# A change to a kernel

A Trainium2 kernel in raw Bass. Each change is traced through the code before it is run; then its result is given, and at the end why.

## The inputs

The reference program's inputs, by name, type and shape:

~~~text
x: float32 [1, 256, 512]
ctx_2048: float32 [1, 4096, 512]
L0_xattn_wq: float32 [512, 2048]
L0_xattn_wk: float32 [512, 512]
L0_xattn_wv: float32 [512, 512]
L0_xattn_wo: float32 [2048, 512]
L0_xattn_wk_ctx: float32 [512, 512]
L0_xattn_wv_ctx: float32 [512, 512]
L0_xattn_q_norm_w: float32 [128]
L0_xattn_k_norm_w: float32 [128]
L0_attn_W_in: float32 [2320, 512]
L0_attn_conv_w: float32 [1280, 4]
L0_attn_conv_b: float32 [1280]
L0_attn_dt_bias: float32 [16]
L0_attn_A_log: float32 [16]
L0_attn_D: float32 [16]
L0_attn_norm_weight: float32 [1024]
L0_attn_W_out: float32 [512, 1024]
L0_ffn_gate_w: float32 [512, 32]
L0_ffn_wg: float32 [32, 512, 192]
L0_ffn_wu: float32 [32, 512, 192]
L0_ffn_wd: float32 [32, 192, 512]
L0_ffn_sg: float32 [512, 384]
L0_ffn_su: float32 [512, 384]
L0_ffn_sd: float32 [384, 512]
~~~

## The kernel

This version passes the check below. Parts that the changes do not touch are left out, as marked.

~~~python
import numpy as np
import concourse.bass as bass
from concourse import mybir
F32 = mybir.dt.float32
F32R = mybir.dt.float32r
ALU = mybir.AluOpType
ACT = mybir.ActivationFunctionType
AX = mybir.AxisListType.X
P = 128
L, DM = 256, 512
TT = L // P
KD = DM // P
TC = 4096
NH, NKV, HD = 16, 4, 128
REP = NH // NKV
TK = TC + L
KTILES = TK // P
CH = 512
SCALE = 1.0 / float(np.sqrt(HD))
BATCH = 256
NBATCH = TC // BATCH
BT = BATCH // P
MASKED = -3.0e38
DI, NS, MH, MP = 1024, 128, 16, 64
DX = DI + 2 * NS
DCONV = 4
NCT = DX // P
DPROJ = 2 * DI + 2 * NS + MH
NE, FE, TOPK, FS = 32, 192, 6, 384
NFS = FS // P
NFT = NFS + NE * FE // P
class Line:
    def __init__(self, nc, ctx, name):
        self.sem = ctx.enter_context(nc.semaphore("done_" + name))
        self.count = 0
        self.steps = []
        self.waited = {}
    def wait(self, *tokens):
        for t in flat(tokens):
            sem, value = t
            if self.waited.get(id(sem), 0) < value:
                self.waited[id(sem)] = value
                self.steps.append(lambda e, s=sem, v=value: e.wait_ge(s, v))
    def put(self, issue, *tokens):
        self.wait(*tokens)
        self.steps.append(issue)
    def do(self, issue, *tokens):
        self.wait(*tokens)
        self.count += 1
        self.steps.append(lambda e: issue(e).then_inc(self.sem, 1))
        return (self.sem, self.count)
    def last(self):
        return (self.sem, self.count) if self.count else None
    def dma(self, out, in_, arrived, *tokens):
        self.wait(*tokens)
        arrived.count += 16
        self.steps.append(lambda e: e.dma_start(out, in_).then_inc(arrived.sem, 16))
        return (arrived.sem, arrived.count)
    def run(self, engine):
        for step in self.steps:
            step(engine)
class Arrival:
    def __init__(self, nc, ctx, name):
        self.sem = ctx.enter_context(nc.semaphore("dma_" + name))
        self.count = 0
def flat(tokens):
    for t in tokens:
        if t is None:
            continue
        if isinstance(t, list):
            yield from flat(t)
        else:
            yield t
class Region:
    def __init__(self, nc, base, size):
        self.nc, self.base, self.size, self.used = nc, base, size, 0
    def take(self, name, shape, dtype=F32, parts=P):
        n = 4 * int(np.prod(shape))
        n = (n + 31) // 32 * 32
        assert self.used + n <= self.size, (name, self.used, n, self.size)
        t = self.nc.alloc_sbuf_tensor_at(name, [parts, *shape], dtype, offset=self.base + self.used)
        self.used += n
        return t
    def again(self):
        return Region(self.nc, self.base, self.size)
def build_program(nc, t):
    from contextlib import ExitStack
    ctx = ExitStack()
    with ctx:
        PE, DVE, ACTE, POOL, SP = (Line(nc, ctx, n) for n in ("pe", "dve", "act", "pool", "sp"))
        def arrival(name):
            return Arrival(nc, ctx, name)
        base = (nc.sbuf_base + 31) // 32 * 32
# ... lines 94 to 99 left out
        bank = [ctx.enter_context(nc.psum_tensor(f"bank{i}", [P, 512], F32)) for i in range(8)]
        bank_free = [[] for _ in range(8)]
        k_spill = nc.dram_tensor("k_spill", (NKV, 2, HD, TK), F32).ap()
        v_spill = nc.dram_tensor("v_spill", (NKV, 2, P, KTILES, HD), F32).ap()
# ... lines 104 to 113 left out
        rstd = keep.take("rstd", [TT, 1])
        c0 = POOL.do(lambda e: e.memset(ident[:, :], 0.0))
        c1 = POOL.do(lambda e: e.memset(ones[:, :], 1.0))
        c2 = POOL.do(lambda e: e.memset(causal[:, 0:2 * P], 0.0))
        POOL.do(lambda e: e.memset(causal[:, 2 * P:], MASKED))
        c3 = POOL.do(lambda e: e.memset(power[:, :], -0.5))
        POOL.do(lambda e: e.affine_select(out=ident[:, :], in_=ident[:, :], compare_op=ALU.not_equal, fill=1.0,
                                          base=0, pattern=[[-1, P]], channel_multiplier=1), c0)
        POOL.do(lambda e: e.affine_select(out=upto[:, :], in_=ones[:, :], compare_op=ALU.is_ge, fill=0.0,
                                          base=0, pattern=[[1, P]], channel_multiplier=-1), c1)
        consts = POOL.do(lambda e: e.affine_select(out=causal[:, P:2 * P], in_=causal[:, P:2 * P], compare_op=ALU.is_ge,
                                                   fill=MASKED, base=0, pattern=[[-1, P]], channel_multiplier=1), c2)
        def layernorm(write_to, ready, eps, x):
            out = []
            for tt in range(TT):
                a = DVE.do(lambda e, tt=tt: e.bn_stats(stats[:, tt, :], x[:, tt, :]), ready)
                b = DVE.do(lambda e, tt=tt: e.bn_aggr(moments[:, tt, :], stats[:, tt, :]), a)
                c = DVE.do(lambda e, tt=tt: e.tensor_scalar(shifted[:, tt, :], moments[:, tt, 1:2], eps, None, ALU.add), b)
                d = POOL.do(lambda e, tt=tt: e.tensor_tensor(rstd[:, tt, :], shifted[:, tt, :], power[:, 0:1], ALU.pow), c, consts)
                out.append(DVE.do(lambda e, tt=tt: e.tensor_scalar(write_to[:, tt, :], x[:, tt, :], moments[:, tt, 0:1],
                                                                   rstd[:, tt, :], ALU.subtract, ALU.mult), d))
            return out
        def transposed(src, ready, copies):
# ... lines 137 to 147 left out
            return out
        front = Region(nc, region["k"].base, region["k"].size + region["v"].size)
        xn = Region(nc, front.base, 4096).take("xn", [TT, DM])
        squares = [front.take(f"squares{i}", [512]) for i in range(2)]
        normed = [front.take(f"normed{i}", [512]) for i in range(2)]
        turned = [front.take(f"turned{i}", [512]) for i in range(2)]
        w_raw = front.take("w_raw", [KD, 512])
        w_hl = [front.take(f"w_hl{i}", [2, KD, 512], F32R) for i in range(2)]
        w_raw_in = arrival("w_raw")
        xnT = front.take("xnT", [2, KD, L], F32R)
        rope_raw = front.take("rope_raw", [TT, 2, HD])
        w_norm = front.take("w_norm", [2, HD])
        rope = front.take("rope", [TT, 2, 2, HD])
        ssq = [front.take(f"ssq{i}", [4]) for i in range(2)]
        rs = [front.take(f"rs{i}", [4]) for i in range(2)]
        back = Region(nc, region["spare"].base, region["spare"].size + 2 * 34816 + region["pt"].size)
        w_ctx = [back.take("w_ctx_hi", [2, KD, 512], F32R), back.take("w_ctx_lo", [2, KD, 512], F32R)]
        NCR = 3
        ctx_raw = [back.take(f"ctx_raw{i}", [BT, KD, P]) for i in range(NCR)]
        ctx_in = [arrival(f"ctx{i}") for i in range(NCR)]
        ctx_hl = [back.take(f"ctx_hl{i}", [2, KD, P], F32R) for i in range(2)]
        k_sq = [back.take(f"k_sq{i}", [512]) for i in range(2)]
        k_normed = [back.take(f"k_normed{i}", [512]) for i in range(2)]
        k_ssq = [back.take(f"k_ssq{i}", [4]) for i in range(2)]
        k_rs = [back.take(f"k_rs{i}", [4]) for i in range(2)]
        k_w = back.take("k_w", [1])
        w_ctx_raw = Region(nc, back.base + back.used, 16384).take("w_ctx_raw", [2, KD, 512])
        k_stage = [back.take(f"k_stage{i}", [NKV, 2, BATCH], F32R) for i in range(2)]
        v_stage = [back.take(f"v_stage{i}", [NKV, 2, BT, HD], F32R) for i in range(2)]
        k_out = [arrival(f"k_spill{i}") for i in range(2)]
        v_out = [arrival(f"v_spill{i}") for i in range(2)]
        qreg = region["q"]
        qT = [qreg.take("qT_hi", [NH, L], F32R), qreg.take("qT_lo", [NH, L], F32R)]
        late = [Region(nc, qreg.base + j * 4 * NH * L + 4 * (NH // 2) * L, 4 * (NH // 2) * L) for j in range(2)]
        k_self = [late[0].take(f"k_self{j}", [NKV, L], F32R) for j in range(2)]
        v_self = [late[1].take(f"v_self{j}", [TT, DM], F32R) for j in range(2)]
        x_here = SP.dma(x_sb[:, :, :], t["x"], arrival("x"))
        w_ctx_in = [arrival(f"w_ctx{j}") for j in range(2)]
        ctx_loaded, ctx_read = {}, {}
        def load_ctx(b):
            if b < NBATCH:
                ctx_loaded[b] = SP.dma(ctx_raw[b % NCR][:, :, :, :], t["ctx"][:, b * BT:(b + 1) * BT], ctx_in[b % NCR],
                                       ctx_read.get(b - NCR))
        load_ctx(0)
        w_ctx_here = [SP.dma(w_ctx_raw[:, j], t["w_ctx"][:, j], w_ctx_in[j]) for j in range(2)]
        sides = [SP.dma(rope_raw[:, :, :, :], t["rope"], arrival("rope")),
                 SP.dma(w_norm[:, 0, :], t["q_norm_w"].partition_broadcast(P), arrival("qw")),
                 SP.dma(w_norm[:, 1, :], t["k_norm_w"].partition_broadcast(P), arrival("kw")),
                 SP.dma(k_w[:, :], t["k_norm_w"].rearrange("(p a) -> p a", a=1), arrival("kwc"))]
        NW = 6
        w_loaded, w_split, w_split_read = {}, {}, {}
        def load_w(c):
            if c < NW:
                w_loaded[c] = SP.dma(w_raw[:, :, :], t["w_qkv"][:, c], w_raw_in, w_split.get(c - 1))
        load_w(0)
        for b in range(1, NCR):
            load_ctx(b)
        def split(dst_hi, dst_lo, src, ready, free=None):
            hi = ACTE.do(lambda e: e.copy(dst_hi, src), ready, free)
            lo = DVE.do(lambda e: e.tensor_tensor(dst_lo, src, dst_hi, ALU.subtract), hi, free)
            return [hi, lo]
        def split_w(c):
            if c < NW:
                z = c % 2
                w_split[c] = split(w_hl[z][:, 0], w_hl[z][:, 1], w_raw[:, :, :], w_loaded[c], w_split_read.get(c - 2))
                load_w(c + 1)
        w_ctx_split = [split(w_ctx[0][:, j], w_ctx[1][:, j], w_ctx_raw[:, j], w_ctx_here[j]) for j in range(2)]
        xn_done = layernorm(xn, x_here, 1e-5, x_sb)
        def to_xnT(tt, src, ready):
            v = src[:, :].rearrange("p (k t) -> p k t", k=KD)
            return split(xnT[:, 0, :, tt * P:(tt + 1) * P], xnT[:, 1, :, tt * P:(tt + 1) * P], v, ready)
        H2 = HD // 2
        def rope_tables():
            for j in range(2):
                w = w_norm[:, j, :]
                for tt in range(TT):
                    POOL.do(lambda e, tt=tt, j=j, w=w: e.tensor_tensor(rope[:, tt, j, 0, :], rope_raw[:, tt, 0, :], w, ALU.mult), sides)
                    for a, b in ((0, H2), (H2, 0)):
                        done = POOL.do(lambda e, tt=tt, j=j, w=w, a=a, b=b: e.tensor_tensor(
                            rope[:, tt, j, 1, a:a + H2], rope_raw[:, tt, 1, a:a + H2], w[:, b:b + H2], ALU.mult), sides)
            return done
        def heads(ap):
            return ap.rearrange("p (h d) -> p h d", h=4)
        def per_head(ap, n=HD):
            return ap.unsqueeze(2).to_broadcast([P, 4, n])
        PROJ, TURN = 6, 7
        side_free = [[], []]
        q_done = [[] for _ in range(NH)]
        self_done, self_pending = {0: [], 1: []}, {}
        NSTEP = NW * TT
        def own_project(n):
            c, tt = n // TT, n % TT
            PE.wait(w_split[c], xnT_done[tt], bank_free[PROJ])
            for k in range(KD):
                for m, (a, w) in enumerate([(0, 0), (0, 1), (1, 0)]):
                    mm = lambda e, a=a, w=w, k=k, m=m: e.matmul(bank[PROJ][:, :], xnT[:, a, k, tt * P:(tt + 1) * P], w_hl[c % 2][:, w, k, :],
                                                                start=k == 0 and m == 0, stop=k == KD - 1 and m == 2)
                    proj = PE.do(mm) if k == KD - 1 and m == 2 else PE.put(mm)
            w_split_read[c] = proj
            return proj
        def own_rotate(n, proj):
            c, tt, z = n // TT, n % TT, n % 2
            if c == 1:
                got = split(v_self[0][:, tt, :], v_self[1][:, tt, :], bank[PROJ][:, :], proj)
                bank_free[PROJ] = got
                self_done[1] += got
# ... lines 254 to 257 left out
            s2 = DVE.do(lambda e: e.tensor_scalar(ssq[z][:, :], ssq[z][:, :], 1.0 / HD, 1e-6, ALU.mult, ALU.add), s1)
            s3 = POOL.do(lambda e: e.tensor_tensor(rs[z][:, :], ssq[z][:, :], power[:, 0:4], ALU.pow), s2)
            nm = DVE.do(lambda e: e.tensor_tensor(heads(normed[z][:, :]), heads(bank[PROJ][:, :]), per_head(rs[z][:, :]), ALU.mult), s3, free)
            bank_free[PROJ] = [nm]
# ... lines 262 to 270 left out
        def own_turn(n):
# ... lines 272 to 281 left out
            if c == 0:
                got = split(k_self[0][:, :, to], k_self[1][:, :, to], src, tp)
                self_done[0] += got
            else:
                h0 = 4 * (c - 2)
                got = split(qT[0][:, h0:h0 + 4, to], qT[1][:, h0:h0 + 4, to], src, tp, spilled[NBATCH] if h0 >= NH // 2 else None)
                for h in range(h0, h0 + 4):
                    q_done[h] += got
            bank_free[TURN] = got
        spilled = {}
        def spill(b, slot, k_ready, v_ready):
            spilled[b] = [
                SP.dma(k_spill[:, :, :, b * BATCH:(b + 1) * BATCH].rearrange("g l p t -> p g l t"), k_stage[slot][:, :, :, :].bitcast(F32), k_out[slot], k_ready),
                SP.dma(v_spill[:, :, :, b * BT:(b + 1) * BT, :].rearrange("g l p t d -> p g l (t d)"),
                       v_stage[slot][:, :, :, :, :].bitcast(F32).rearrange("p g l t d -> p g l (t d)"), v_out[slot], v_ready)]
            return spilled[b]
        def spill_self():
            b = NBATCH
            spilled[b] = []
            for j in range(2):
                spilled[b].append(SP.dma(k_spill[:, j, :, TC:TK].rearrange("g p t -> p g t"), k_self[j][:, :, :].bitcast(F32), arrival(f"k_self{j}"), self_done[0]))
                spilled[b] += [SP.dma(v_spill[:, j, :, b * BT + tt, :].rearrange("g p d -> p g d"),
                                      v_self[j][:, tt, :].bitcast(F32).rearrange("p (g d) -> p g d", g=NKV), arrival(f"v_self{j}{tt}"), self_done[1]) for tt in range(TT)]
        stage_free = [[], []]
        kT = Region(nc, region["k"].base, 34816).take("kT", [2, TK], F32R)
        vN = Region(nc, region["v"].base, 34816).take("vN", [2, KTILES, HD], F32R)
        PIECE = 1024
        NPIECE = -(-TK // PIECE)
        k_in = [arrival(f"k{i}") for i in range(NPIECE)]
        v_in = [arrival(f"v{i}") for i in range(NPIECE)]
        k_here, v_here = {}, {}
        def piece_batches(i):
            return [spilled[b] for b in range(i * PIECE // BATCH, min((i + 1) * PIECE, TK) // BATCH)]
        def load_k(g, i, free):
            lo, hi = i * PIECE, min((i + 1) * PIECE, TK)
            k_here[g, i] = SP.dma(kT[:, :, lo:hi].bitcast(F32), k_spill[g][:, :, lo:hi].rearrange("l p t -> p l t"), k_in[i], free, piece_batches(i))
        def load_v(g, i, free):
            lo, hi = i * PIECE // P, min((i + 1) * PIECE, TK) // P
            v_here[g, i] = SP.dma(vN[:, :, lo:hi, :].bitcast(F32).rearrange("p l t d -> p l (t d)"),
                                  v_spill[g][:, :, lo:hi, :].rearrange("l p t d -> p l (t d)"), v_in[i], free, piece_batches(i))
        NT = TC // P
        hl_free = [[], []]
        hl_done = {}
        work_free = [[], []]
        k_ready, v_ready = {}, {}
        pend = {}
        def split_ctx(i):
            b, s, z = i // BT, i % BT, i % 2
            src = ctx_raw[b % NCR][:, s]
            hi = ACTE.do(lambda e: e.copy(ctx_hl[z][:, 0], src), ctx_loaded[b], hl_free[z])
            lo = POOL.do(lambda e: e.tensor_tensor(ctx_hl[z][:, 1], src, ctx_hl[z][:, 0], ALU.subtract), hi, hl_free[z])
            hl_done[i] = [hi, lo]
            if s == BT - 1:
                ctx_read[b] = [hi, lo]
                load_ctx(b + NCR)
        def project(i):
            z = i % 2
            kb, vb = bank[z], bank[2 + z]
            PE.wait(hl_done[i], w_ctx_split, bank_free[z], bank_free[2 + z])
            order = [(0, 0), (0, 1), (1, 0)]
            for k in range(KD):
                for n, (a, w) in enumerate(order):
                    for j, dst in ((0, kb), (1, vb)):
                        mm = lambda e, a=a, w=w, j=j, dst=dst, k=k, n=n: e.matmul(
                            dst[:, :], ctx_hl[z][:, a, k, :], w_ctx[w][:, j, k, :],
                            start=k == 0 and n == 0, stop=k == KD - 1 and n == 2)
                        done = PE.do(mm) if k == KD - 1 and n == 2 else PE.put(mm)
            hl_free[z] = [done]
            return done
        def after(i, done):
            z, b, s = i % 2, i // BT, i % BT
            slot = b % 2
            free = work_free[z]
            sq = ACTE.do(lambda e: e.activation(k_sq[z][:, :], bank[z][:, :], ACT.Square), done, free)
            s1 = DVE.do(lambda e: e.reduce_sum(k_ssq[z][:, :], heads(k_sq[z][:, :]), AX), sq, free)
            s2 = DVE.do(lambda e: e.tensor_scalar(k_ssq[z][:, :], k_ssq[z][:, :], 1.0 / HD, 1e-6, ALU.mult, ALU.add), s1)
            s3 = POOL.do(lambda e: e.tensor_tensor(k_rs[z][:, :], k_ssq[z][:, :], power[:, 0:4], ALU.pow), s2, free)
            src = bank[2 + z][:, :].rearrange("p (g d) -> p g d", g=NKV)
            vs = split(v_stage[slot][:, :, 0, s, :], v_stage[slot][:, :, 1, s, :], src, done, stage_free[slot])
            bank_free[2 + z] = vs
            v_ready.setdefault(b, []).extend(vs)
            nm = DVE.do(lambda e: e.tensor_tensor(heads(k_normed[z][:, :]), heads(bank[z][:, :]), per_head(k_rs[z][:, :]), ALU.mult), s3, free)
            bank_free[z] = [nm]
            pend[i] = nm
        def turn(i):
            z, b, s = i % 2, i // BT, i % BT
            slot, tb = b % 2, 4 + i % 2
            PE.wait(pend[i], bank_free[tb])
            for g in range(NKV):
                tr = lambda e, g=g: e.transpose(bank[tb][:, g * P:(g + 1) * P], k_normed[z][:, g * HD:(g + 1) * HD], ident[:, :])
                tp = PE.do(tr) if g == NKV - 1 else PE.put(tr)
            work_free[z] = [tp]
            src = bank[tb][:, :].rearrange("p (g t) -> p g t", g=NKV)
            hi_at, lo_at = (k_stage[slot][:, :, j, s * P:(s + 1) * P] for j in range(2))
            hi = ACTE.do(lambda e: e.activation(hi_at, src, ACT.Copy, scale=k_w[:, 0:1]), tp, sides, stage_free[slot])
            lo = DVE.do(lambda e: e.scalar_tensor_tensor(out=lo_at, in0=src, scalar=k_w[:, 0:1], in1=hi_at, op0=ALU.mult, op1=ALU.subtract), hi)
            bank_free[tb] = [hi, lo]
            k_ready.setdefault(b, []).extend([hi, lo])
            if s == BT - 1:
                stage_free[slot] = spill(b, slot, k_ready[b], v_ready[b])
        FIRST_OWN = 2
        split_ctx(0)
        for i in range(NT):
            if i + 1 < NT:
                split_ctx(i + 1)
            done = project(i)
            if i == 0:
                xnT_done = transposed(xn, xn_done, to_xnT)
                rope_done = rope_tables()
            if i >= 1:
                turn(i - 1)
            after(i, done)
            n, half = divmod(i - FIRST_OWN, 2)
            if half == 0 and n % TT == 0 and n >= 0:
                if n == 0:
                    split_w(0)
                split_w(n // TT + 1)
            if 0 <= n < NSTEP:
                if half == 0:
                    own_rotate(n, own_project(n))
                else:
                    own_turn(n)
                    if n == 2 * TT - 1:
                        spill_self()
                    if n == NSTEP - 1:
                        stage1_done = [PE.last(), DVE.last(), ACTE.last(), POOL.last()]
        turn(NT - 1)
        for i in range(NPIECE):
            load_k(0, i, stage1_done)
            load_v(0, i, stage1_done)
        stage2_done = [PE.last(), DVE.last(), ACTE.last(), POOL.last(), spilled[NBATCH - 1], spilled[NBATCH - 2], spilled[NBATCH]]
        s_buf = [region["s01"].take(f"scores{i}", [TK]) for i in range(2)] + [region["s23"].take(f"scores{i}", [TK]) for i in range(2, 4)]
        NPT = 4
        sp = region["spare"]
        pT = [[reg.take(f"pT_hi{i}", [512], F32R), reg.take(f"pT_lo{i}", [512], F32R)] for i, reg in enumerate([region["pt"]] * 3 + [sp])]
        NCHK = TC // CH + 1
        chunk_max = [sp.take(f"chunk_max{i}", [NCHK]) for i in range(4)]
        row_max = [sp.take(f"row_max{i}", [1]) for i in range(4)]
        neg_max = [sp.take(f"neg_max{i}", [1]) for i in range(4)]
        NEXP = 4
        sums = [sp.take(f"sums{i}", [2, NEXP]) for i in range(2)]
        den = [sp.take(f"den{i}", [2, 1]) for i in range(2)]
        rden = [sp.take(f"rden{i}", [2, 1]) for i in range(2)]
        diag = [sp.take(f"diag{i}", [2, P]) for i in range(2)]
        rden_all = [sp.take(f"rden_all{i}", [2 * P]) for i in range(2)]
        outT = Region(nc, region["q"].base, 16384).take("outT", [NH, L])
        s_free = [list(stage2_done) for _ in range(4)]
        pt_free = [list(stage2_done) for _ in range(NPT)]
        small_free = [list(stage2_done) for _ in range(2)]
        maxed, expd, scored = {}, {}, {}
        pcount = [0]
        exp_parts = []
        def score(h, qt, c):
            r = 2 * (h % 2) + qt
            g = h // REP
            lo = c * CH
            n = CH if c < NCHK - 1 else L
            b = pcount[0] % 3
            pcount[0] += 1
            PE.wait(k_here[g, lo // PIECE], q_done[h], bank_free[b])
            for m, (a, w) in enumerate([(0, 0), (0, 1), (1, 0)]):
                mm = lambda e, a=a, w=w, m=m: e.matmul(bank[b][:, 0:n], qT[a][:, h, qt * P:(qt + 1) * P], kT[:, w, lo:lo + n],
                                                       start=m == 0, stop=m == 2)
                done = PE.do(mm) if m == 2 else PE.put(mm)
            scored[h, qt, c] = done
            if c < NCHK - 1:
                got = DVE.do(lambda e: e.tensor_scalar(s_buf[r][:, lo:lo + n], bank[b][:, 0:n], 1.0, None, ALU.mult, ALU.max,
                                                       accum_out=chunk_max[r][:, c:c + 1]), done, s_free[r])
            else:
                mask = causal[:, (1 - qt) * P:(3 - qt) * P]
                got = DVE.do(lambda e: e.tensor_tensor_reduce(out=s_buf[r][:, lo:lo + n], in0=bank[b][:, 0:n], in1=mask, scale=1.0,
                                                              scalar=MASKED, op0=ALU.add, op1=ALU.max,
                                                              accum_out=chunk_max[r][:, c:c + 1]), done, s_free[r])
            bank_free[b] = [got]
            maxed.setdefault((h, qt), []).append(got)
        def exponentials(h, qt):
            r, z = 2 * (h % 2) + qt, h % 2
            expd[h, qt] = []
            m1 = DVE.do(lambda e: e.reduce_max(row_max[r][:, :], chunk_max[r][:, :], AX), maxed[h, qt])
            m2 = DVE.do(lambda e: e.tensor_scalar(neg_max[r][:, :], row_max[r][:, :], -SCALE, None, ALU.mult), m1, s_free[r])
            step = 1024
            def part(i):
                lo, hi = i * step, (i + 1) * step if i < NEXP - 1 else TK
                expd[h, qt].append((hi, ACTE.do(lambda e: e.activation(
                    s_buf[r][:, lo:hi], s_buf[r][:, lo:hi], ACT.Exp, bias=neg_max[r][:, 0:1], scale=SCALE,
                    accum_out=sums[z][:, qt, i:i + 1]), m2, small_free[z])))
            exp_parts.extend(lambda i=i: part(i) for i in range(NEXP))
        def exp_of(h, qt, kt):
            return next(tok for hi, tok in expd[h, qt] if (kt + 1) * P <= hi)
        ptcount = [0]
        reads = {}
        def weigh(h, kk):
            z = h % 2
            n = ptcount[0]
            ptcount[0] += 1
            tb, ring = (3, 4, 7)[n % 3], pT[n % NPT]
            cols, at = [], 0
            PE.wait(bank_free[tb])
            for kt in (2 * kk, 2 * kk + 1):
                start = at
                for qt in range(2):
                    PE.wait(exp_of(h, qt, kt))
                    tr = lambda e, kt=kt, qt=qt, at=at: e.transpose(bank[tb][:, at:at + P], s_buf[2 * z + qt][:, kt * P:(kt + 1) * P], ident[:, :])
                    if kt == 2 * kk + 1 and qt == 1:
                        tp = PE.do(tr)
                    else:
                        PE.put(tr)
                    at += P
                cols.append((kt, start, at))
            hi = ACTE.do(lambda e: e.copy(ring[0][:, 0:at], bank[tb][:, 0:at]), tp, pt_free[n % NPT])
            lo = DVE.do(lambda e: e.tensor_tensor(ring[1][:, 0:at], bank[tb][:, 0:at], ring[0][:, 0:at], ALU.subtract), hi, pt_free[n % NPT])
            bank_free[tb] = [hi, lo]
            if kk == KTILES // 2 - 1:
                for qt in range(2):
                    s_free[2 * z + qt] = [tp]
            return lambda: accumulate(h, kk, cols, ring, n, hi, lo)
        def accumulate(h, kk, cols, ring, n, hi, lo):
# ... lines 499 to 503 left out
            for kt, a, b in cols:
                for m, (v, p) in enumerate([(0, 0), (0, 1), (1, 0)]):
                    last = kt == KTILES - 1 and m == 2
                    mm = lambda e, kt=kt, a=a, b=b, v=v, p=p, first=(kt == 0 and m == 0), last=last: e.matmul(
                        ob[:, L - (b - a):L], vN[:, v, kt, :], ring[p][:, a:b], start=first, stop=last)
                    done = PE.do(mm) if m == 2 and kt % 2 else PE.put(mm)
            pt_free[n % NPT] = [done]
            reads[h, kk] = done
        spread_done, inverted = {}, {}
        def invert_sums(h):
            z = h % 2
            r1 = DVE.do(lambda e: e.reduce_sum(den[z][:, :, 0], sums[z][:, :, :], AX), expd[h, 0][-1][1], expd[h, 1][-1][1])
            r2 = DVE.do(lambda e: e.reciprocal(rden[z][:, :, 0], den[z][:, :, 0]), r1, small_free[z])
            r3 = [DVE.do(lambda e, qt=qt: e.tensor_scalar(diag[z][:, qt, :], ident[:, :], rden[z][:, qt, 0:1], None, ALU.mult), r2) for qt in range(2)]
            inverted[h] = r3
        def spread_sums(h):
            z = h % 2
            b = pcount[0] % 3
            pcount[0] += 1
            r3 = inverted[h]
            spread = PE.do(lambda e: e.matmul(bank[b][:, 0:L], ones[:, :], diag[z][:, :, :].rearrange("p a b -> p (a b)"), start=True, stop=True), r3, bank_free[b])
            cp = ACTE.do(lambda e: e.copy(rden_all[z][:, :], bank[b][:, 0:L]), spread)
            bank_free[b] = [cp]
            spread_done[h] = cp
        def finish_head(h):
            z = h % 2
            o = DVE.do(lambda e: e.tensor_tensor(outT[:, h, :], bank[5 + z][:, 0:L], rden_all[z][:, :], ALU.mult), spread_done[h],
                       reads[h, KTILES // 2 - 1], [scored[h, qt, NCHK - 1] for qt in range(2)])
            bank_free[5 + z] = [o]
            small_free[z] = [o]
            return o
        NPAIR = KTILES // 2
        chunks = [(qt, c) for qt in range(2) for c in range(NCHK)]
        out_done = {}
        def score_some(h, todo, count):
            g = h // REP
            for _ in range(min(count, len(todo))):
                qt, c = todo.pop(0)
                score(h, qt, c)
                if c == NCHK - 1:
                    exponentials(h, qt)
                if h % REP == REP - 1 and qt == 1 and g + 1 < NKV:
                    if c % 2 == 1:
                        load_k(g + 1, c // 2, [scored[h, 1, c], scored[h, 0, c]])
                    elif c == NCHK - 1:
                        load_k(g + 1, c // 2, [scored[h, 1, c], scored[h, 0, c]])
        score_some(0, list(chunks), len(chunks))
        LAG = 2
        INVERT_AT, SPREAD_AT = 6, 12
        behind = []
        def oldest():
            h, kk, products = behind.pop(0)
            products()
            g = h // REP
            if h % REP == REP - 1 and g + 1 < NKV and (kk % 4 == 3 or kk == NPAIR - 1):
                load_v(g + 1, kk // 4, reads[h, kk])
            if kk == NPAIR - 1:
                out_done[h] = finish_head(h)
        while exp_parts:
            exp_parts.pop(0)()
        for h in range(NH):
            todo = list(chunks) if h + 1 < NH else []
            for kk in range(NPAIR):
                behind.append((h, kk, weigh(h, kk)))
                if exp_parts and kk > 0:
                    exp_parts.pop(0)()
                score_some(h + 1, todo, 2 if kk % 3 != 2 else 1)
                if len(behind) > LAG:
                    oldest()
                if kk == INVERT_AT:
                    invert_sums(h)
                if kk == SPREAD_AT:
                    spread_sums(h)
            while len(exp_parts) > 3:
                exp_parts.pop(0)()
            if h == NH - 1:
                while behind:
                    oldest()
            if h == NH - 2:
                wo_sb = Region(nc, region["k"].base, 34816).take("wo_sb", [NH, DM])
                in_a = [Region(nc, region["s01"].base, 34816)]
                w_z = in_a[0].take("w_z", [KD, DI])
                w_xa = in_a[0].take("w_xa", [KD, DI])
                w_xb = sp.take("w_xb", [KD, 2 * NS + MH])
                wo_here = SP.dma(wo_sb[:, :, :], t["wo"], arrival("wo"), [scored[NH - 1, q_, c_] for q_ in range(2) for c_ in (NCHK - 1,)])
                w_in_here = [SP.dma(w_xb[:, :, :], t["w_in"][:, :, 2 * DI:], arrival("w_xb"), stage2_done),
                             SP.dma(w_xa[:, :, :], t["w_in"][:, :, DI:2 * DI], arrival("w_xa"), s_free[0]),
                             SP.dma(w_z[:, :, :], t["w_in"][:, :, 0:DI], arrival("w_z"), s_free[0])]
        for tt in range(TT):
            b = tt
            PE.wait(wo_here, list(out_done.values()), bank_free[b])
            for h in range(NH):
                mm = lambda e, b=b, h=h, tt=tt: e.matmul(bank[b][:, :], outT[:, h, tt * P:(tt + 1) * P], wo_sb[:, h, :], start=h == 0, stop=h == NH - 1)
                done = PE.do(mm) if h == NH - 1 else PE.put(mm)
            got = DVE.do(lambda e, b=b, tt=tt: e.tensor_tensor(x_sb[:, tt, :], x_sb[:, tt, :], bank[b][:, :], ALU.add), done)
            bank_free[b] = [got]
        x1_done = got
        wo_read = done
        attn_done = [PE.last(), DVE.last(), ACTE.last(), POOL.last()]
        m23 = region["s23"].again()
        uT = m23.take("uT", [KD, L])
        PAD = DCONV - 1
# ... lines 606 to 613 left out
        state = mp.take("state", [DI])
        mq = Region(nc, region["q"].base + 24576, 8192)
        y = mq.take("y", [TT, DI])
        xD = Region(nc, region["s01"].base + 24576, 8192).take("xD", [TT, DI])
        xds = Region(nc, region["k"].base + 5 * 6144, 4096).take("xds", [DI])
        un = Region(nc, region["q"].base + 24576, 4096).take("un", [TT, DM])
# ... lines 620 to 642 left out
        NRAW, NHL = 5, 4
# ... lines 644 to 649 left out
        def load_e(j):
            if j < NFT:
                e_here[j] = SP.dma(e_raw[j % NRAW][:, :, :], t["experts"][j], e_in[j % NRAW], e_read.get(j - NRAW, wo_read))
# ... lines 653 to 655 left out
        def to_uT(tt, src, ready):
            return ACTE.do(lambda e: e.copy(uT[:, :, tt * P:(tt + 1) * P], src[:, :].rearrange("p (k t) -> p k t", k=KD)), ready, attn_done)
# ... lines 658 to 665 left out
        order = [8, 9, 0, 1, 2, 3, 4, 5, 6, 7]
# ... lines 667 to 780 left out
        bank_free[2] = [bn]
# ... lines 782 to 865 left out
        def to_fT(tt, src, ready):
            v = src[:, :].rearrange("p (k t) -> p k t", k=KD)
            sl = slice(tt * P, (tt + 1) * P)
            a = ACTE.do(lambda e: e.copy(fT[:, :, sl], v), ready, mamba_done)
            got = split(fT_hl[0][:, :, sl], fT_hl[1][:, :, sl], v, a)
            split_done.extend(got)
            return [a, *got]
        fT_done = transposed(fn, fn_done, to_fT)
        def split_e(j):
            src, dst = e_raw[j % NRAW], e_hl[j % NHL]
            free = hl_read.get(j - NHL, [in_read, wo_read] if j < NHL else None)
            hi = ACTE.do(lambda e: e.copy(dst[:, 0], src[:, :, :]), e_here[j], free)
            lo = DVE.do(lambda e: e.tensor_tensor(dst[:, 1], src[:, :, :], dst[:, 0], ALU.subtract), hi, free)
            e_split[j] = [hi, lo]
            e_read[j] = [hi, lo]
            load_e(j + NRAW)
        def up(j):
            b = j % 3
            w = e_hl[j % NHL]
            PE.wait(e_split[j], split_done, bank_free[b])
            for m in range(2):
                for k in range(KD):
                    for n, (a, x) in enumerate([(0, 0), (0, 1), (1, 0)]):
                        mm = lambda e, m=m, k=k, a=a, x=x, n=n: e.matmul(
                            bank[b][:, m * L:(m + 1) * L], w[:, a, m, k * P:(k + 1) * P], fT_hl[x][:, k, :],
                            start=k == 0 and n == 0, stop=k == KD - 1 and n == 2)
                        done = PE.do(mm) if m == 1 and k == KD - 1 and n == 2 else PE.put(mm)
            return done
# ... lines 894 to 949 left out
        bank_free[3] = [sg_]
        ctc = DVE.do(lambda e: e.tensor_copy(cT[:, :], bank[6][0:NE, 0:L]), ct_)
        bank_free[6] = [ctc]
        comb_ready, fc_free = {}, [[mamba_done], [mamba_done]]
        fc_in = [arrival(f"flat{i}") for i in range(2)]
        for q in range(NE // 4):
            z = q % 2
            row = SP.dma(flat_c[z][0:1, :].rearrange("o (e t) -> o e t", e=4), cT[4 * q:4 * q + 4, :], fc_in[z], ctc, fc_free[z])
            pbk = POOL.do(lambda e, q=q, z=z: e.partition_broadcast(comb[:, 4 * q:4 * q + 4, :].rearrange("p e t -> p (e t)"), flat_c[z][0:1, :]), row, mamba_done)
            fc_free[z] = [pbk]
            for e_ in range(4 * q, 4 * q + 4):
# ... lines 961 to 963 left out
        for j in range(NFT):
            if j >= 1 and j + 2 < NFT:
                split_e(j + 2)
            done = up(j)
# ... lines 968 to 973 left out
        for tt in range(TT):
            o = DVE.do(lambda e, tt=tt: e.tensor_tensor(o_sb[:, tt, :], x_sb[:, tt, :], bank[4 + tt][:, :], ALU.add), last, fT_done)
            outs.append(SP.dma(t["out"][:, tt], o_sb[:, tt, :], arrival(f"out{tt}"), o))
        SP.wait(outs, *spilled.values())
        block = ctx.enter_context(nc.Block())
        @block.tensor
        def _(e):
            PE.run(e)
        @block.vector
        def _(e):
            DVE.run(e)
        @block.scalar
        def _(e):
            ACTE.run(e)
        @block.gpsimd
        def _(e):
            POOL.run(e)
        @block.sync
        def _(e):
            SP.run(e)
def laid_out(i):
    def tiles(w):
        return w.reshape(-1, P, w.shape[-1]).transpose(1, 0, 2)
    a = {}
    a["x"] = i["x"][0].reshape(TT, P, DM).transpose(1, 0, 2)
    a["ctx"] = i["ctx_2048"][0].reshape(TC // P, P, KD, P).transpose(3, 0, 2, 1)
    wq = tiles(i["L0_xattn_wq"]).reshape(P, KD, 4, 512).transpose(0, 2, 1, 3)
    wk, wv = (tiles(i[n])[:, None] for n in ("L0_xattn_wk", "L0_xattn_wv"))
    a["w_qkv"] = np.concatenate([wk, wv, wq], 1)
    a["w_ctx"] = np.stack([tiles(i["L0_xattn_wk_ctx"]), tiles(i["L0_xattn_wv_ctx"])], 1)
    a["wo"] = tiles(i["L0_xattn_wo"])
    a["q_norm_w"], a["k_norm_w"] = i["L0_xattn_q_norm_w"], i["L0_xattn_k_norm_w"]
    a["w_in"] = tiles(i["L0_attn_W_in"].T)
    a["w_out"] = tiles(i["L0_attn_W_out"].T)
    a["conv_w"] = i["L0_attn_conv_w"].reshape(NCT, P, DCONV).transpose(1, 0, 2)
    a["conv_b"] = i["L0_attn_conv_b"].reshape(NCT, P).T
    a["norm_weight"] = i["L0_attn_norm_weight"].reshape(DI // P, P).T
    a["dt_bias"], a["a_log"], a["d"] = i["L0_attn_dt_bias"], i["L0_attn_A_log"], i["L0_attn_D"]
    a["gate_w"] = tiles(i["L0_ffn_gate_w"])
    def hidden(shared, experts):
        w = np.concatenate([shared[:, :], experts.transpose(1, 0, 2).reshape(DM, NE * FE)], 1)
        return w.reshape(KD, P, NFT, P).transpose(2, 1, 0, 3).reshape(NFT, P, 512)
    wd = np.concatenate([i["L0_ffn_sd"], i["L0_ffn_wd"].reshape(NE * FE, DM)], 0).reshape(NFT, P, DM)
    a["experts"] = np.stack([hidden(i["L0_ffn_sg"], i["L0_ffn_wg"]), hidden(i["L0_ffn_su"], i["L0_ffn_wu"]), wd], 2)
    inv_freq = (np.float32(1.0) / np.float32(10000.0) ** (np.arange(0, HD, 2, dtype=np.float32) / np.float32(HD))).astype(np.float32)
    freqs = np.outer(np.arange(L, dtype=np.float32), inv_freq).astype(np.float32)
    cos, sin = np.cos(freqs), np.sin(freqs)
    table = np.stack([np.concatenate([cos, cos], 1), np.concatenate([-sin, sin], 1)], 1).astype(np.float32)
    a["rope"] = table.reshape(TT, P, 2, HD).transpose(1, 0, 2, 3)
    return {k: np.ascontiguousarray(v) for k, v in a.items()}
def kernel(**inputs):
    import concourse.bacc as _bacc
# ... lines 1026 to 1029 left out
    for name, a in laid_out({k: np.asarray(v) for k, v in inputs.items()}).items():
        arrays[f"in_{name}"] = a
        tensors[name] = nc.dram_tensor(f"in_{name}", a.shape, _mybir.dt.from_np(a.dtype), kind="ExternalInput").ap()
    tensors["out"] = nc.dram_tensor("out_x", (P, TT, DM), F32, kind="ExternalOutput").ap()
    build_program(nc, tensors)
    r = _run(nc, [arrays], core_ids=[0])
    got = r.results[0]["out_x"]
    return np.ascontiguousarray(np.asarray(got).transpose(1, 0, 2).reshape(1, L, DM))
~~~

## The check

Each version is built for the chip and then run in the instruction-level simulator with its race detector on. The run must end, and the outputs must be finite and agree with the reference within bounds. A version can fail by a data race, a semaphore race, a deadlock, NaN or inf, wrong values, a read of memory that it has not written, or a refusal by the build. The simulator fills memory that was never written with NaN and refuses most reads of bytes that still belong to an earlier tile. The race detector takes semaphore waits and drains, with what follows from them, as order. Queue order serves between TensorE's matmuls and transposes, except in the row-tile case below; on another engine it does not order a compute instruction's write after an earlier compute instruction's read, whatever the distance. It also counts as data races, when nothing orders them, two engines on one PSUM bank and 32-partition quadrant, reads included; two matmuls from different row tiles of one tiling mode into one bank and quadrant; and two Pool instructions in which different Q7 cores both read or both write the same 16 partitions, the cores being counted from each operand's start partition. A wait on an engine's compute instruction covers its earlier compute instructions. Most reads of SBUF or PSUM bytes last written under another tensor's name are refused, padding included.

## Change 1, to the kernel above

~~~diff
--- before.py
+++ after.py
@@ -161,7 +161,7 @@
         ssq = [front.take(f"ssq{i}", [4]) for i in range(2)]
         rs = [front.take(f"rs{i}", [4]) for i in range(2)]
         back = Region(nc, region["spare"].base, region["spare"].size + 2 * 34816 + region["pt"].size)
-        w_ctx = [back.take("w_ctx_hi", [2, KD, 512], F32R), back.take("w_ctx_lo", [2, KD, 512], F32R)]
+        w_ctx = [back.take("w_ctx_hi", [KD, 2, 512], F32R), back.take("w_ctx_lo", [KD, 2, 512], F32R)]
         NCR = 3
         ctx_raw = [back.take(f"ctx_raw{i}", [BT, KD, P]) for i in range(NCR)]
         ctx_in = [arrival(f"ctx{i}") for i in range(NCR)]
@@ -171,7 +171,7 @@
         k_ssq = [back.take(f"k_ssq{i}", [4]) for i in range(2)]
         k_rs = [back.take(f"k_rs{i}", [4]) for i in range(2)]
         k_w = back.take("k_w", [1])
-        w_ctx_raw = Region(nc, back.base + back.used, 16384).take("w_ctx_raw", [2, KD, 512])
+        w_ctx_raw = Region(nc, back.base + back.used, 16384).take("w_ctx_raw", [KD, 2, 512])
         k_stage = [back.take(f"k_stage{i}", [NKV, 2, BATCH], F32R) for i in range(2)]
         v_stage = [back.take(f"v_stage{i}", [NKV, 2, BT, HD], F32R) for i in range(2)]
         k_out = [arrival(f"k_spill{i}") for i in range(2)]
@@ -182,14 +182,14 @@
         k_self = [late[0].take(f"k_self{j}", [NKV, L], F32R) for j in range(2)]
         v_self = [late[1].take(f"v_self{j}", [TT, DM], F32R) for j in range(2)]
         x_here = SP.dma(x_sb[:, :, :], t["x"], arrival("x"))
-        w_ctx_in = [arrival(f"w_ctx{j}") for j in range(2)]
+        w_ctx_in = [arrival(f"w_ctx{k}") for k in range(KD)]
         ctx_loaded, ctx_read = {}, {}
         def load_ctx(b):
             if b < NBATCH:
                 ctx_loaded[b] = SP.dma(ctx_raw[b % NCR][:, :, :, :], t["ctx"][:, b * BT:(b + 1) * BT], ctx_in[b % NCR],
                                        ctx_read.get(b - NCR))
         load_ctx(0)
-        w_ctx_here = [SP.dma(w_ctx_raw[:, j], t["w_ctx"][:, j], w_ctx_in[j]) for j in range(2)]
+        w_ctx_here = [SP.dma(w_ctx_raw[:, k], t["w_ctx"][:, k], w_ctx_in[k]) for k in range(KD)]
         sides = [SP.dma(rope_raw[:, :, :, :], t["rope"], arrival("rope")),
                  SP.dma(w_norm[:, 0, :], t["q_norm_w"].partition_broadcast(P), arrival("qw")),
                  SP.dma(w_norm[:, 1, :], t["k_norm_w"].partition_broadcast(P), arrival("kw")),
@@ -211,7 +211,23 @@
                 z = c % 2
                 w_split[c] = split(w_hl[z][:, 0], w_hl[z][:, 1], w_raw[:, :, :], w_loaded[c], w_split_read.get(c - 2))
                 load_w(c + 1)
-        w_ctx_split = [split(w_ctx[0][:, j], w_ctx[1][:, j], w_ctx_raw[:, j], w_ctx_here[j]) for j in range(2)]
+        NT = TC // P
+        hl_free = [[], []]
+        hl_done = {}
+        work_free = [[], []]
+        k_ready, v_ready = {}, {}
+        pend = {}
+        def split_ctx(i):
+            b, s, z = i // BT, i % BT, i % 2
+            src = ctx_raw[b % NCR][:, s]
+            hi = ACTE.do(lambda e: e.copy(ctx_hl[z][:, 0], src), ctx_loaded[b], hl_free[z])
+            lo = POOL.do(lambda e: e.tensor_tensor(ctx_hl[z][:, 1], src, ctx_hl[z][:, 0], ALU.subtract), hi, hl_free[z])
+            hl_done[i] = [hi, lo]
+            if s == BT - 1:
+                ctx_read[b] = [hi, lo]
+                load_ctx(b + NCR)
+        split_ctx(0)
+        w_ctx_split = [split(w_ctx[0][:, k], w_ctx[1][:, k], w_ctx_raw[:, k], w_ctx_here[k]) for k in range(KD)]
         xn_done = layernorm(xn, x_here, 1e-5, x_sb)
         def to_xnT(tt, src, ready):
             v = src[:, :].rearrange("p (k t) -> p k t", k=KD)
@@ -319,31 +335,17 @@
             lo, hi = i * PIECE // P, min((i + 1) * PIECE, TK) // P
             v_here[g, i] = SP.dma(vN[:, :, lo:hi, :].bitcast(F32).rearrange("p l t d -> p l (t d)"),
                                   v_spill[g][:, :, lo:hi, :].rearrange("l p t d -> p l (t d)"), v_in[i], free, piece_batches(i))
-        NT = TC // P
-        hl_free = [[], []]
-        hl_done = {}
-        work_free = [[], []]
-        k_ready, v_ready = {}, {}
-        pend = {}
-        def split_ctx(i):
-            b, s, z = i // BT, i % BT, i % 2
-            src = ctx_raw[b % NCR][:, s]
-            hi = ACTE.do(lambda e: e.copy(ctx_hl[z][:, 0], src), ctx_loaded[b], hl_free[z])
-            lo = POOL.do(lambda e: e.tensor_tensor(ctx_hl[z][:, 1], src, ctx_hl[z][:, 0], ALU.subtract), hi, hl_free[z])
-            hl_done[i] = [hi, lo]
-            if s == BT - 1:
-                ctx_read[b] = [hi, lo]
-                load_ctx(b + NCR)
         def project(i):
             z = i % 2
             kb, vb = bank[z], bank[2 + z]
-            PE.wait(hl_done[i], w_ctx_split, bank_free[z], bank_free[2 + z])
+            PE.wait(hl_done[i], bank_free[z], bank_free[2 + z])
             order = [(0, 0), (0, 1), (1, 0)]
             for k in range(KD):
+                PE.wait(w_ctx_split[k])
                 for n, (a, w) in enumerate(order):
                     for j, dst in ((0, kb), (1, vb)):
                         mm = lambda e, a=a, w=w, j=j, dst=dst, k=k, n=n: e.matmul(
-                            dst[:, :], ctx_hl[z][:, a, k, :], w_ctx[w][:, j, k, :],
+                            dst[:, :], ctx_hl[z][:, a, k, :], w_ctx[w][:, k, j, :],
                             start=k == 0 and n == 0, stop=k == KD - 1 and n == 2)
                         done = PE.do(mm) if k == KD - 1 and n == 2 else PE.put(mm)
             hl_free[z] = [done]
@@ -380,7 +382,6 @@
             if s == BT - 1:
                 stage_free[slot] = spill(b, slot, k_ready[b], v_ready[b])
         FIRST_OWN = 2
-        split_ctx(0)
         for i in range(NT):
             if i + 1 < NT:
                 split_ctx(i + 1)
@@ -392,9 +393,9 @@
                 turn(i - 1)
             after(i, done)
             n, half = divmod(i - FIRST_OWN, 2)
-            if half == 0 and n % TT == 0 and n >= 0:
-                if n == 0:
-                    split_w(0)
+            if i == 0:
+                split_w(0)
+            if half == 1 and n % TT == 0 and n >= 0:
                 split_w(n // TT + 1)
             if 0 <= n < NSTEP:
                 if half == 0:
@@ -405,10 +406,23 @@
                         spill_self()
                     if n == NSTEP - 1:
                         stage1_done = [PE.last(), DVE.last(), ACTE.last(), POOL.last()]
-        turn(NT - 1)
-        for i in range(NPIECE):
-            load_k(0, i, stage1_done)
-            load_v(0, i, stage1_done)
+            if n == NSTEP:
+                early = [(load, p) for load in (load_k, load_v) for p in range(NPIECE) if p != NPIECE - 2]
+            if n >= NSTEP:
+                for _ in range(2):
+                    if early and (i > NT - 2 or early[0][1] != NPIECE - 3):
+                        load, p = early.pop(0)
+                        load(0, p, stage1_done)
+        projected = done
+        pcount = [0]
+        def finish_projections():
+            turn(NT - 1)
+            while early:
+                load, p = early.pop(0)
+                load(0, p, stage1_done)
+            load_k(0, NPIECE - 2, stage1_done)
+            load_v(0, NPIECE - 2, stage1_done)
+        finish_projections()
         stage2_done = [PE.last(), DVE.last(), ACTE.last(), POOL.last(), spilled[NBATCH - 1], spilled[NBATCH - 2], spilled[NBATCH]]
         s_buf = [region["s01"].take(f"scores{i}", [TK]) for i in range(2)] + [region["s23"].take(f"scores{i}", [TK]) for i in range(2, 4)]
         NPT = 4
@@ -425,11 +439,10 @@
         diag = [sp.take(f"diag{i}", [2, P]) for i in range(2)]
         rden_all = [sp.take(f"rden_all{i}", [2 * P]) for i in range(2)]
         outT = Region(nc, region["q"].base, 16384).take("outT", [NH, L])
-        s_free = [list(stage2_done) for _ in range(4)]
+        s_free = [[projected], [projected], list(stage2_done), list(stage2_done)]
         pt_free = [list(stage2_done) for _ in range(NPT)]
-        small_free = [list(stage2_done) for _ in range(2)]
+        small_free = [[projected], [projected]]
         maxed, expd, scored = {}, {}, {}
-        pcount = [0]
         exp_parts = []
         def score(h, qt, c):
             r = 2 * (h % 2) + qt
@@ -547,7 +560,14 @@
                         load_k(g + 1, c // 2, [scored[h, 1, c], scored[h, 0, c]])
                     elif c == NCHK - 1:
                         load_k(g + 1, c // 2, [scored[h, 1, c], scored[h, 0, c]])
-        score_some(0, list(chunks), len(chunks))
+        late_c = [NCHK - 3, NCHK - 2]
+        first = [(qt, c) for qt in range(2) for c in range(NCHK) if c not in late_c] + [(qt, c) for qt in range(2) for c in late_c]
+        for qt, c in first:
+            score(0, qt, c)
+            if c == late_c[-1]:
+                exponentials(0, qt)
+        ahead = list(chunks)
+        score_some(1, ahead, 4)
         LAG = 2
         INVERT_AT, SPREAD_AT = 6, 12
         behind = []
@@ -562,7 +582,7 @@
         while exp_parts:
             exp_parts.pop(0)()
         for h in range(NH):
-            todo = list(chunks) if h + 1 < NH else []
+            todo = (ahead if h == 0 else list(chunks)) if h + 1 < NH else []
             for kk in range(NPAIR):
                 behind.append((h, kk, weigh(h, kk)))
                 if exp_parts and kk > 0:
@@ -1000,7 +1020,7 @@
     wq = tiles(i["L0_xattn_wq"]).reshape(P, KD, 4, 512).transpose(0, 2, 1, 3)
     wk, wv = (tiles(i[n])[:, None] for n in ("L0_xattn_wk", "L0_xattn_wv"))
     a["w_qkv"] = np.concatenate([wk, wv, wq], 1)
-    a["w_ctx"] = np.stack([tiles(i["L0_xattn_wk_ctx"]), tiles(i["L0_xattn_wv_ctx"])], 1)
+    a["w_ctx"] = np.stack([tiles(i["L0_xattn_wk_ctx"]), tiles(i["L0_xattn_wv_ctx"])], 2)
     a["wo"] = tiles(i["L0_xattn_wo"])
     a["q_norm_w"], a["k_norm_w"] = i["L0_xattn_q_norm_w"], i["L0_xattn_k_norm_w"]
     a["w_in"] = tiles(i["L0_attn_W_in"].T)
~~~

### Trace

1. Hunks in order.
- `w_ctx` becomes `[KD, 2, 512]` twice. `w_ctx_raw` gets the same shape.
- `w_ctx_in` has four semaphores, with one load per k.
- `split_ctx` and its dictionaries move up, `split_ctx(0)` is issued before the weight splits, and the splits run per k.
- `project` waits per k and indexes `[:, k, j, :]`.
- `split_w(0)` moves to i == 0, and later splits move to half == 1.
- Group 0 K/V loads move partly into the loop through a list `early`. The semaphores are `k_in`, `v_in` and the buffers `kT`, `vN`.
- `finish_projections` holds `turn(NT - 1)` and the remaining loads.
- `s_free[0]`, `s_free[1]` and `small_free` become `[projected]`.
- Head 0's scores are reordered, and four scores of head 1 run ahead (`ahead`).
- The host stack axis is 2.

2. Weights layout. `tiles` gives [128, 4, 512]. Stacking on axis 2 gives [128, 4, 2, 512], and `t["w_ctx"][:, k]` is [128, 2, 512], equal to `w_ctx_raw[:, k]`. `w_ctx[w][:, k, j, :]` picks K for j=0 and V for j=1, as `dst` expects. Sizes stay at 16384 bytes. The values close.

3. Is every slice waited on before the matmul reads it? `PE.wait(w_ctx_split[k])` precedes the six matmuls of that k and holds both the ACT and DVE tokens. `w_ctx_raw` is overlaid by `k_stage`, which starts at the same offset. The first write there, in turn(0), waits on `tp`, which follows all four k waits in project(0) on the PE. The overlay is ordered.

4. Moved `split_ctx(0)`. It uses `ctx_loaded[0]`, set by `load_ctx(0)` above it, and an empty `hl_free[0]`. At i=0 the loop issues `split_ctx(1)`, with s=1, which records `ctx_read[0]` and calls `load_ctx(3)`. Batches 1 and 2 were already loaded. No name is used before it is defined.

5. `split_w` timing. split_w(0) runs at i=0. For half == 1 and even n, i=3 gives split_w(1), i=7 gives split_w(2), i=11 gives split_w(3) and i=19 gives split_w(5). `own_project(2)` with c=1 runs at i=6, after i=3. split_w(2) needs `w_split_read[0]`, set by own_project(1) at i=4. split_w(3) needs `w_split_read[1]`, last set at i=8. Both slots are guarded by a token that already exists.

6. Early loads. NPIECE = ceil(4352/1024) = 5 and NSTEP = 6*2 = 12. `n, half = divmod(i - 2, 2)`. `stage1_done` is set at n=11, half=1, which is i=25. How often is `if n == NSTEP:` true? i=26 gives (12, 0) and i=27 gives (12, 1), so it is true twice. The line does not test `half`.
- i=26: `early` = [(k,0),(k,1),(k,2),(k,4),(v,0),(v,1),(v,2),(v,4)]. Two pops give load_k(0,0) and load_k(0,1). `k_in[0].count` = 16 and `k_in[1].count` = 16.
- i=27: the list is built afresh with (k,0) first. Two pops give load_k(0,0) and load_k(0,1) again. The counts become 32.
- i=28 to 30: the head is (k,2), piece 2 = NPIECE - 3, and i > 30 is false, so nothing is issued.
- i=31: k2 and k4. Afterwards v0, v1, v2, v4, then k3 and v3.

7. Does anything order the two loads of `kT[:, :, 0:1024]`? The wait tokens of both are `stage1_done` and `piece_batches(0)`, that is `spilled[0..3]`. At i=27 `Line.wait` finds all of them already in `waited` and appends nothing. `k_here[0, 0]` from i=26 is passed to no wait on SP. SP work issued in between: `split_ctx(28)` has s=0 and loads nothing, and turn(26) has s=0 and spills nothing. `split_w` has no call at n=12, half 1 that loads, since `c < NW` fails for 7. So the SP stream holds k0, k1, k0, k1 back to back.

8. Could queue order serve? The Trainium skill's DMA page says that two DMAs through the same engine are not ordered. Descriptors are pipelined, and the order the page offers is a wait on the first DMA's completion semaphore. The check also takes only waits and drains, with what follows from them, as order between two DMA writes. The two DMAs write the same bytes of `kT` on all 128 partitions, so this is an unordered write after write. The data is identical, which keeps values right but does not give order.

9. Do the semaphores give a further fault? The only printed waits on `k_in[0]` in group 0 use `k_here[0, 0]`, now value 32, which needs all increments of both DMAs. No wait for 16 is issued, so no consumer passes early. The finding is the overlapping write rather than the wait.

10. Are the early loads safe against `front`? `stage1_done` takes the last tokens of four engines at i=25, after own_turn(11), the last user of `front`. Piece 4 needs `spilled[16]`, made at n=3. No deadlock follows, because SP waits on work whose loads were issued before.

11. `s_free` by `projected`. Offsets in `back`: `w_ctx` ends at 32768, `ctx_raw` at 45056, `ctx_hl` at 53248, and `k_sq` follows. Taken tensors of `spare` sum to 13248 bytes, `w_xb` included. The region order is in left-out lines. If s01 follows `spare`, it ends near 50912, and everything below is read by PE or by splits that PE waited on. `small_free` covers `sums` and later tensors, all inside `w_ctx_hi`. With that order the token suffices; the order itself is not visible.

12. Score order. Head 0 runs c = 0..5, 8 for both rows, then 6 and 7. The exponentials fire at c=7, with nine `maxed` entries. `finish_head(0)` waits for `scored[0, qt, 8]`, no longer the last score, but `reads[0, 16]` is a later PE token and covers c=7. Head 1's four early scores use r=2 with `stage2_done`, and `todo = ahead` has 14 left. Banks 0 to 2 carry `bank_free` from after(30) and after(31). These close.

13. Weighing. The repeated loads at i=26 and i=27 are certain in the issued program: `if n == NSTEP:` rebuilds the list, and no wait separates the pairs. The s01 overlay rests on hidden lines and appears sound. The forecast is a data race between two DMA writes into `kT` pieces 0 and 1. The remaining doubt is whether the detector reports two writes issued from one DMA queue.

Verdict before the run: it fails with a data race (chance of passing: 14 in 100).

### Result

The version failed with a data race.

~~~text
RaceCondition: Single-core race (core 0)
WRITE(kT_104) without proper synchronization with prior op WRITE(kT_104) that updates dma_k0 to 16, but this WRITE only waited on dma_k0 >= 0. Both are SDMA packets (numbered per (queue, engine) ring, over the whole run, in the order their producers registered them): prior is packets on HWDGE queue of SP (qSPDynamicHW) engines 0,1,2,3,4,5,6,7,8,9,10,11,12,13,14,15 (#63 on engine 0); current is packets on HWDGE queue of SP (qSPDynamicHW) engines 0,1,2,3,4,5,6,7,8,9,10,11,12,13,14,15 (#65 on engine 0): same ring (engine 0), but no packet from #63 up to (not including) #65 carries DMB or WB, and  [cut]
Prior Instruction I-12813 :  SP DMACopy wait:S[dma_v_spill1]>=32 out=[dt.float32@kT_104_set:[[8704, 128], [4352, 2], [1, 1024]]] in=[dt.float32@k_spill_set:[[4352, 128], [557056, 2], [1, 1024]]] queue=qSPDynamicHW mode=Copy oob_is_err=True cce_op=AluOpType.bypass single_packet=False ant_dge_precooked=True  update:S[dma_k0]+=16
Current Instruction I-12823 :  SP DMACopy out=[dt.float32@kT_104_set:[[8704, 128], [4352, 2], [1, 1024]]] in=[dt.float32@k_spill_set:[[4352, 128], [557056, 2], [1, 1024]]] queue=qSPDynamicHW mode=Copy oob_is_err=True cce_op=AluOpType.bypass single_packet=False ant_dge_precooked=True  update:S[dma_k0]+=16
~~~

## Trying a fix

Steps 6 to 8 found this: I-12813 and I-12823, both writing `kT_104` and updating `dma_k0`, are packets #63 and #65 on engine 0; the later waited only for 0. The message is cut after "and". The list must be built once, so `if n == NSTEP:` needs a `half` test.

~~~diff
--- before.py
+++ after.py
@@ -407,5 +407,5 @@
                     if n == NSTEP - 1:
                         stage1_done = [PE.last(), DVE.last(), ACTE.last(), POOL.last()]
-            if n == NSTEP:
+            if n == NSTEP and half == 0:
                 early = [(load, p) for load in (load_k, load_v) for p in range(NPIECE) if p != NPIECE - 2]
             if n >= NSTEP:
~~~

The list is built only at i=26, which issues k0 and k1. At i=27 to 30 the head is k2 and stays; i=31 issues k2 and k4, and `finish_projections` issues the rest, so all ten loads occur once. Piece 3 still follows `spilled[15]`. No space or semaphore is added. The risk is a hidden second fault in the `[projected]` overlays, since the region order is likely but not printed. Chance of passing: 88 in 100.

The patched version passed the check.

The pass confirms that building `early` only at i = 26 removes the repeated loads; the patched version was not run on a chip. The patch cures the fault, adds no wait and gives up neither the early loads nor any other part of the change. The same run accepts the `[projected]` tokens together with the rest, but no run tested that hunk alone, and the forecast's region order was likely only, since its lines are left out.

## Why change 1 failed

Within one DMA ring a later write is not ordered after an earlier one; by the Trainium skill's DMA page, only the first DMA's full completion count gives that order. Before the change each group 0 piece was loaded once, by `for i in range(NPIECE):`, and the loads of later groups wait for the scores or products that read the old piece.

On a chip the duplicate would do no harm by the code. Both copies write the same bytes from `k_spill` batches already spilled. Readers wait for `k_here[0, 0]`, value 32, which needs both copies' full increments. Only the checker objects (not run on a chip).

The trace in hindsight. The forecast was right, with the reported cause. Step 6 decided it by counting two trips for the `n == NSTEP` test; steps 7 and 8, which showed that neither a wait nor queue order separates the copies, hold as well.

Recounted: 13248 spare bytes, 50912 for the overlay end, 14 chunks left in `ahead`, and the split trips at i = 3, 7, 11 and 19 all hold. Step 11 rested on the left-out region order.

The result settles the doubt in step 13: the detector does report two writes on one DMA ring. The patched version keeps the `[projected]` tokens, the reordered scores and the per-k weight waits, so the check accepts those together.

To carry over. When a loop builds a work list under a test on a quotient from `divmod`, count how many trips satisfy the test. If a load is then issued twice to one buffer, look for a wait on the first load's full completion count, or on work that itself waited for that count, since already-met tokens add none.
